# Routing stage on the Vector engine: paired fp16 parity codes, the rebuilt fill of `mt`, and the reordered position steps

A Trainium2 kernel in raw Bass, reviewed for correctness before it was run.

## The reference

~~~python
import numpy as np
import jax
import jax.numpy as jnp
def _softmax(x, axis=-1):
    return jax.nn.softmax(x, axis=axis)
def _gelu(x):
    return jax.nn.gelu(x, approximate=True)
def _silu(x):
    return jax.nn.silu(x)
def _sigmoid(x):
    return jax.nn.sigmoid(x)
def _layernorm(x, axis=-1, eps=1e-05):
    m = jnp.mean(x, axis=axis, keepdims=True)
    v = jnp.var(x, axis=axis, keepdims=True)
    return (x - m) / jnp.sqrt(v + eps)
def _scatter_add(tgt, idx, src, axis=0):
    return tgt.at[idx].add(src)
def _segment_sum(src, seg, n):
    return jax.ops.segment_sum(src, seg, n)
kernel_name = 'mk_adj_ffn_d2_adj_r2_75583d'
def setup_inputs(seed: int=0):
    np.random.seed(seed)
    _w = jnp.asarray
    def _rec_inputs():
        import jax
        import jax.numpy as jnp
        _gk = jax.random.key(seed)
        x = -8.015e-05 + 0.9999 * jax.random.normal(jax.random.fold_in(_gk, 1), (128, 128, 128), jnp.float32)
        _a = jax.random.bernoulli(jax.random.fold_in(_gk, 2), 0.125, (128, 128, 128))
        _a = jnp.logical_or(_a, jnp.swapaxes(_a, -1, -2))
        _a = jnp.logical_or(_a, jnp.eye(128, dtype=bool))
        _af = _a.astype(jnp.float32)
        _af = _af * jax.random.uniform(jax.random.fold_in(_gk, 3), (128, 128, 128), jnp.float32, 0.05, 0.999837)
        adj = _af
        _nm = jnp.ones((128, 128), dtype=bool)
        nodemask = jnp.where(_nm, 1.0, 0.0).astype(jnp.float32)
        return (x, adj, nodemask)
    x, adj, nodemask = _rec_inputs()
    def _L0_gnn_setup():
        import jax, jax.numpy as jnp
        import numpy as np
        GROUPS = [list(range(25)), [0, 1, 2, 3, 4, 5, 6, 7, 8], [0, 9, 10, 11, 12, 13, 14], [6, 7, 8, 12, 13, 14], [3, 4, 5, 9, 10, 11]]
        B, N, D_IN, D_HID = (4096, 25, 128, 256)
        def _graph_conv(x, adj, W, b):
            n = adj.shape[-1]
            A = adj + jnp.eye(n, dtype=adj.dtype)
            deg = jnp.sum(A, axis=-1)
            deg_safe = jnp.where(deg == 0, 1.0, deg)
            dinv = jnp.where(deg == 0, 0.0, deg_safe ** (-0.5))
            norm_adj = dinv[:, :, None] * A * dinv[:, None, :]
            support = jnp.einsum('bnd,de->bne', x, W)
            out = jnp.einsum('bnm,bme->bne', norm_adj, support) + b
            return jax.nn.relu(out)
        key = jax.random.key(seed)
        ks = jax.random.split(key, 7)
        s1 = float(np.sqrt(6.0 / (D_IN + D_HID)))
        s2 = float(np.sqrt(6.0 / (D_HID + D_IN)))
        return {'x': jax.random.normal(ks[0], (B, N, D_IN), dtype=jnp.float32), 'adj': jax.random.uniform(ks[1], (B, N, N), dtype=jnp.float32), 'W1': jax.random.uniform(ks[2], (5, D_IN, D_HID), jnp.float32, -s1, s1), 'b1': jnp.zeros((5, D_HID), dtype=jnp.float32), 'W2': jax.random.uniform(ks[3], (5, D_HID, D_IN), jnp.float32, -s2, s2), 'b2': jnp.zeros((5, D_IN), dtype=jnp.float32), 'fusion_w': jnp.ones((5,), dtype=jnp.float32)}
    _L0_gnn_all = _L0_gnn_setup()
    _L0_gnn_in = {k: v for k, v in _L0_gnn_all.items() if k in ('W1', 'b1', 'W2', 'b2', 'fusion_w')}
    del _L0_gnn_all
    def _L0_ffn_setup():
        import jax, jax.numpy as jnp
        import numpy as np
        B, S, D, H, E, K = (8, 4096, 128, 512, 8, 2)
        key = jax.random.key(seed)
        ks = jax.random.split(key, 7)
        s_in = 1.0 / np.sqrt(D)
        s_hid = 1.0 / np.sqrt(H)
        return {'x': jax.random.normal(ks[0], (B, S, D), dtype=jnp.float32), 'Wg': jax.random.uniform(ks[1], (E, D), jnp.float32, -s_in, s_in), 'bg': jax.random.uniform(ks[2], (E,), jnp.float32, -s_in, s_in), 'W1': jax.random.uniform(ks[3], (E, H, D), jnp.float32, -s_in, s_in), 'b1': jax.random.uniform(ks[4], (E, H), jnp.float32, -s_in, s_in), 'W2': jax.random.uniform(ks[5], (E, D, H), jnp.float32, -s_hid, s_hid), 'b2': jax.random.uniform(ks[6], (E, D), jnp.float32, -s_hid, s_hid)}
    _L0_ffn_all = _L0_ffn_setup()
    _L0_ffn_in = {k: v for k, v in _L0_ffn_all.items() if k in ('Wg', 'bg', 'W1', 'b1', 'W2', 'b2')}
    del _L0_ffn_all
    def _L1_gnn_setup():
        import jax, jax.numpy as jnp
        import numpy as np
        EPS = 1e-08
        key = jax.random.key(seed)
        kH, kA, kW = jax.random.split(key, 3)
        B, N, IN, OUT = (32, 256, 128, 128)
        H = jax.random.normal(kH, (B, N, IN), dtype=jnp.float32)
        A = jax.random.uniform(kA, (B, N, N), dtype=jnp.float32)
        mask = jnp.ones((B, N), dtype=jnp.float32)
        W = jax.random.normal(kW, (OUT, IN), dtype=jnp.float32) * (1.0 / np.sqrt(IN))
        b = jnp.zeros((OUT,), dtype=jnp.float32)
        return {'H': H, 'A': A, 'mask': mask, 'W': W, 'b': b}
    _L1_gnn_all = _L1_gnn_setup()
    _L1_gnn_in = {k: v for k, v in _L1_gnn_all.items() if k in ('W', 'b')}
    del _L1_gnn_all
    def _L1_ffn_setup():
        import jax, jax.numpy as jnp
        import numpy as np
        B, A = (2048, 8)
        IN, OUT = (128, 128)
        SH1, SH2 = (128, 128)
        EH1, EH2 = (128, 64)
        E, TOPK = (4, 2)
        def _shared_mlp(x, W1, b1, W2, b2, W3, b3):
            h = jax.nn.relu(x @ W1 + b1)
            h = jax.nn.relu(h @ W2 + b2)
            return h @ W3 + b3
        def _experts_mlp(x, eW1, eb1, eW2, eb2, eW3, eb3):
            h = jax.nn.relu(jnp.einsum('baf,efh->ebah', x, eW1) + eb1[:, None, None, :])
            h = jax.nn.relu(jnp.einsum('ebah,ehg->ebag', h, eW2) + eb2[:, None, None, :])
            o = jnp.einsum('ebag,ego->ebao', h, eW3) + eb3[:, None, None, :]
            return jnp.moveaxis(o, 0, -1)
        key = jax.random.key(seed)
        ks = jax.random.split(key, 16)
        s = 0.05
        return {'x': jax.random.normal(ks[0], (B, A, IN), jnp.float32), 'sW1': jax.random.normal(ks[1], (IN, SH1), jnp.float32) * s, 'sb1': jnp.zeros((SH1,), jnp.float32), 'sW2': jax.random.normal(ks[2], (SH1, SH2), jnp.float32) * s, 'sb2': jnp.zeros((SH2,), jnp.float32), 'sW3': jax.random.normal(ks[3], (SH2, OUT), jnp.float32) * s, 'sb3': jnp.zeros((OUT,), jnp.float32), 'eW1': jax.random.normal(ks[4], (E, IN, EH1), jnp.float32) * s, 'eb1': jnp.zeros((E, EH1), jnp.float32), 'eW2': jax.random.normal(ks[5], (E, EH1, EH2), jnp.float32) * s, 'eb2': jnp.zeros((E, EH2), jnp.float32), 'eW3': jax.random.normal(ks[6], (E, EH2, OUT), jnp.float32) * s, 'eb3': jnp.zeros((E, OUT), jnp.float32), 'gW': jax.random.normal(ks[7], (IN, E), jnp.float32) * s, 'gb': jnp.zeros((E,), jnp.float32)}
    _L1_ffn_all = _L1_ffn_setup()
    _L1_ffn_in = {k: v for k, v in _L1_ffn_all.items() if k in ('sW1', 'sb1', 'sW2', 'sb2', 'sW3', 'sb3', 'eW1', 'eb1', 'eW2', 'eb2', 'eW3', 'eb3', 'gW', 'gb')}
    del _L1_ffn_all
    return {'x': x, 'adj': adj, 'nodemask': nodemask, 'L0_gnn_W1': _L0_gnn_in['W1'], 'L0_gnn_b1': _L0_gnn_in['b1'], 'L0_gnn_W2': _L0_gnn_in['W2'], 'L0_gnn_b2': _L0_gnn_in['b2'], 'L0_gnn_fusion_w': _L0_gnn_in['fusion_w'], 'L0_ffn_Wg': _L0_ffn_in['Wg'], 'L0_ffn_bg': _L0_ffn_in['bg'], 'L0_ffn_W1': _L0_ffn_in['W1'], 'L0_ffn_b1': _L0_ffn_in['b1'], 'L0_ffn_W2': _L0_ffn_in['W2'], 'L0_ffn_b2': _L0_ffn_in['b2'], 'L1_gnn_W': _L1_gnn_in['W'], 'L1_gnn_b': _L1_gnn_in['b'], 'L1_ffn_sW1': _L1_ffn_in['sW1'], 'L1_ffn_sb1': _L1_ffn_in['sb1'], 'L1_ffn_sW2': _L1_ffn_in['sW2'], 'L1_ffn_sb2': _L1_ffn_in['sb2'], 'L1_ffn_sW3': _L1_ffn_in['sW3'], 'L1_ffn_sb3': _L1_ffn_in['sb3'], 'L1_ffn_eW1': _L1_ffn_in['eW1'], 'L1_ffn_eb1': _L1_ffn_in['eb1'], 'L1_ffn_eW2': _L1_ffn_in['eW2'], 'L1_ffn_eb2': _L1_ffn_in['eb2'], 'L1_ffn_eW3': _L1_ffn_in['eW3'], 'L1_ffn_eb3': _L1_ffn_in['eb3'], 'L1_ffn_gW': _L1_ffn_in['gW'], 'L1_ffn_gb': _L1_ffn_in['gb']}
def reference(x, adj, nodemask, L0_gnn_W1, L0_gnn_b1, L0_gnn_W2, L0_gnn_b2, L0_gnn_fusion_w, L0_ffn_Wg, L0_ffn_bg, L0_ffn_W1, L0_ffn_b1, L0_ffn_W2, L0_ffn_b2, L1_gnn_W, L1_gnn_b, L1_ffn_sW1, L1_ffn_sb1, L1_ffn_sW2, L1_ffn_sb2, L1_ffn_sW3, L1_ffn_sb3, L1_ffn_eW1, L1_ffn_eb1, L1_ffn_eW2, L1_ffn_eb2, L1_ffn_eW3, L1_ffn_eb3, L1_ffn_gW, L1_ffn_gb):
    import jax
    import jax.numpy as jnp
    def _L0_gnn_ref(x, adj, W1, b1, W2, b2, fusion_w):
        import jax, jax.numpy as jnp
        import numpy as np
        GROUPS = [list(range(25)), [0, 1, 2, 3, 4, 5, 6, 7, 8], [0, 9, 10, 11, 12, 13, 14], [6, 7, 8, 12, 13, 14], [3, 4, 5, 9, 10, 11]]
        B, N, D_IN, D_HID = (4096, 25, 128, 256)
        def _graph_conv(x, adj, W, b):
            n = adj.shape[-1]
            A = adj + jnp.eye(n, dtype=adj.dtype)
            deg = jnp.sum(A, axis=-1)
            deg_safe = jnp.where(deg == 0, 1.0, deg)
            dinv = jnp.where(deg == 0, 0.0, deg_safe ** (-0.5))
            norm_adj = dinv[:, :, None] * A * dinv[:, None, :]
            support = jnp.einsum('bnd,de->bne', x, W)
            out = jnp.einsum('bnm,bme->bne', norm_adj, support) + b
            return jax.nn.relu(out)
        norm_w = jax.nn.softmax(fusion_w)
        fused = jnp.zeros_like(x)
        for g, idx_list in enumerate(GROUPS):
            idx = jnp.asarray(idx_list)
            x_g = x[:, idx, :]
            adj_g = adj[:, idx][:, :, idx]
            h = _graph_conv(x_g, adj_g, W1[g], b1[g])
            out_g = _graph_conv(h, adj_g, W2[g], b2[g])
            fused = fused.at[:, idx, :].add(norm_w[g] * out_g)
        return fused
    def _L0_ffn_ref(x, Wg, bg, W1, b1, W2, b2):
        import jax, jax.numpy as jnp
        import numpy as np
        B, S, D, H, E, K = (8, 4096, 128, 512, 8, 2)
        gate_scores = jnp.einsum('bsd,ed->bse', x, Wg) + bg
        topk_scores, topk_idx = jax.lax.top_k(gate_scores, K)
        topk_probs = jax.nn.softmax(topk_scores, axis=-1)
        combine = jnp.sum(topk_probs[..., None] * jax.nn.one_hot(topk_idx, E, dtype=x.dtype), axis=-2)
        out = jnp.zeros_like(x)
        for e in range(E):
            h = jax.nn.relu(jnp.einsum('bsd,hd->bsh', x, W1[e]) + b1[e])
            y = jnp.einsum('bsh,dh->bsd', h, W2[e]) + b2[e]
            out = out + combine[..., e:e + 1] * y
        return out
    def _L1_gnn_ref(H, A, mask, W, b):
        import jax, jax.numpy as jnp
        import numpy as np
        EPS = 1e-08
        N = A.shape[-1]
        A_hat = A + jnp.eye(N, dtype=A.dtype)
        deg = A_hat.sum(axis=-1)
        dis = (deg + EPS) ** (-0.5)
        A_norm = dis[:, :, None] * A_hat * dis[:, None, :]
        H_lin = jnp.einsum('bni,oi->bno', H, W) + b
        out = jnp.einsum('bnm,bmo->bno', A_norm, H_lin)
        out = out * mask[:, :, None]
        return jax.nn.relu(out)
    def _L1_ffn_ref(x, sW1, sb1, sW2, sb2, sW3, sb3, eW1, eb1, eW2, eb2, eW3, eb3, gW, gb):
        import jax, jax.numpy as jnp
        import numpy as np
        B, A = (2048, 8)
        IN, OUT = (128, 128)
        SH1, SH2 = (128, 128)
        EH1, EH2 = (128, 64)
        E, TOPK = (4, 2)
        def _shared_mlp(x, W1, b1, W2, b2, W3, b3):
            h = jax.nn.relu(x @ W1 + b1)
            h = jax.nn.relu(h @ W2 + b2)
            return h @ W3 + b3
        def _experts_mlp(x, eW1, eb1, eW2, eb2, eW3, eb3):
            h = jax.nn.relu(jnp.einsum('baf,efh->ebah', x, eW1) + eb1[:, None, None, :])
            h = jax.nn.relu(jnp.einsum('ebah,ehg->ebag', h, eW2) + eb2[:, None, None, :])
            o = jnp.einsum('ebag,ego->ebao', h, eW3) + eb3[:, None, None, :]
            return jnp.moveaxis(o, 0, -1)
        all_out = _experts_mlp(x, eW1, eb1, eW2, eb2, eW3, eb3)
        shared = _shared_mlp(x, sW1, sb1, sW2, sb2, sW3, sb3)
        gates = jax.nn.softmax(x @ gW + gb, axis=-1)
        topv, topi = jax.lax.top_k(gates, TOPK)
        topw = jax.nn.softmax(topv, axis=-1)
        sel = jnp.take_along_axis(all_out, topi[:, :, None, :], axis=-1)
        gated = jnp.sum(sel * topw[:, :, None, :], axis=-1)
        return shared + gated
    x = x + _L0_gnn_ref(_layernorm(x, axis=-1), adj, L0_gnn_W1, L0_gnn_b1, L0_gnn_W2, L0_gnn_b2, L0_gnn_fusion_w)
    x = x + _L0_ffn_ref(_layernorm(x, axis=-1), L0_ffn_Wg, L0_ffn_bg, L0_ffn_W1, L0_ffn_b1, L0_ffn_W2, L0_ffn_b2)
    x = x + _L1_gnn_ref(_layernorm(x, axis=-1), adj, nodemask, L1_gnn_W, L1_gnn_b)
    x = x + _L1_ffn_ref(_layernorm(x, axis=-1), L1_ffn_sW1, L1_ffn_sb1, L1_ffn_sW2, L1_ffn_sb2, L1_ffn_sW3, L1_ffn_sb3, L1_ffn_eW1, L1_ffn_eb1, L1_ffn_eW2, L1_ffn_eb2, L1_ffn_eW3, L1_ffn_eb3, L1_ffn_gW, L1_ffn_gb)
    return x
_drawn_inputs = setup_inputs
def setup_inputs(seed=0):
    import zlib
    import numpy as np
    out = dict(_drawn_inputs(seed))
    spreads = {'L0_gnn_b1': (0.0, 0.78),
     'L0_gnn_b2': (0.0, 0.595),
     'L0_gnn_fusion_w': (1.0, 0.6),
     'L1_gnn_b': (0.0, 0.1),
     'L1_ffn_sb1': (0.0, 0.583),
     'L1_ffn_sb2': (0.0, 0.1),
     'L1_ffn_sb3': (0.0, 0.1),
     'L1_ffn_eb1': (0.0, 0.8),
     'L1_ffn_eb2': (0.0, 0.469),
     'L1_ffn_eb3': (0.0, 0.1),
     'L1_ffn_gb': (0.0, 0.351)}
    factors = {'L0_ffn_b1': 3.538, 'L0_ffn_b2': 2.67}
    for name, (base, spread) in spreads.items():
        noise = np.random.default_rng([zlib.crc32(name.encode()), seed]).standard_normal(out[name].shape)
        drawn = base * np.exp(spread * noise) if base else spread * noise
        out[name] = jnp.asarray(drawn.astype(out[name].dtype))
    for name, factor in factors.items():
        out[name] = (out[name] * factor).astype(out[name].dtype)
    return out
~~~

## The kernel before

This version passed the check below.

Parts that the change does not touch are left out, as marked.

~~~python
import numpy as np
import concourse.bass as bass
from concourse import mybir
from contextlib import ExitStack
F32 = mybir.dt.float32
F16 = mybir.dt.float16
F32R = mybir.dt.float32r
I32 = mybir.dt.int32
U16 = mybir.dt.uint16
ALU = mybir.AluOpType
ACT = mybir.ActivationFunctionType
AX = mybir.AxisListType
P = 128
B = 128
N = P
D = P
R = 4
W = R * P
GROUPS = [list(range(25)), [0, 1, 2, 3, 4, 5, 6, 7, 8], [0, 9, 10, 11, 12, 13, 14], [6, 7, 8, 12, 13, 14],
          [3, 4, 5, 9, 10, 11]]
GN = [len(g) for g in GROUPS]
GPT = [P // n for n in GN]
GB = [-(-(-(-B // k)) // R) for k in GPT]
GOFF = [sum(GN[:g]) for g in range(len(GROUPS))]
GR = sum(GN)
NG = max(GN)
NGB = sum(GB)
GHID = 256
E0 = 8
H0 = 512
HC = H0 // P
TILE = 512
NT = (2 * B * N + E0 * (TILE - 1)) // TILE
NTP = NT
TB = 8
MB = B // TB
AHEAD = 5
NCOL = NTP * R
WW = HC * P + HC * D
EW = WW + HC + 2
E1 = 4
KV = 97
GA = 5
GWID = GHID + 2 * D + 2 + D
BIG = -3.0e38
CODE = 1024
def consts():
# ... lines 48 to 55 left out
    b8 = (np.arange(E0)[None, :] < np.arange(E0)[:, None]).astype(np.float32)
    cf = np.concatenate([
        ident,
        np.broadcast_to(np.arange(E0, 0, -1, dtype=np.float32), (P, E0)),
# ... lines 60 to 72 left out
    for k in range(R):
        for e in range(E1):
            selp[k * E1 + e::R * E1, k, e // 2, (e % 2) * 64:(e % 2) * 64 + 64] = 1
    return cf, ch, sel, selp
CF_ID, CF_PRI, CF_B8, CF_J = 0, P, P + E0, P + E0 + E0 * E0
CF_C = CF_J + NTP
CF_Q = CF_C + B
CF_W = CF_Q + E0 + 2
CH_U, CH_1, CH_I, CH_H = 0, P, 2 * P, 3 * P
CH_W = 3 * P + NCOL
def build(nc, x_tok, x_grp, a_grp, w_grp, fus, wg, bg, w_exp, a_t, w_gcn, b_gcn, mask_t,
          w_s, b_s, e_w1, e_w2, e_w3, b_e, b_out, gw, gb, cf_d, ch_d, sel_d, selp_d, out):
    xln_d = nc.dram_tensor("xln_scratch", (B * N, D), F32, kind="Internal").ap()
    y_d = nc.dram_tensor("expert_rows_scratch", (NTP * TILE, D), F32, kind="Internal").ap()
    c_d = [nc.dram_tensor(f"group_rows_scratch{g}", (GB[g] * R * GPT[g] * GN[g], D), F32, kind="Internal").ap()
           for g in range(len(GROUPS))]
    top = ExitStack()
    with top:
        def alloc(ctx, name, shape, dt=F32):
            return ctx.enter_context(nc.sbuf_tensor(name, shape, dt))
        def bank(ctx, name, shape, dt=F32):
            return ctx.enter_context(nc.psum_tensor(name, shape, dt))
        def sem(name):
            return top.enter_context(nc.semaphore(name))
# ... lines 97 to 121 left out
        xtok = alloc(top, "xtok", [P, B, D])
        cf = alloc(top, "cf", [P, CF_W])
        ch = alloc(top, "ch", [P, CH_W], F16)
        mhalf = alloc(top, "mhalf", [P, 2 * R])
        ident = cf[:, CF_ID:CF_ID + P]
        pos_i = alloc(top, "pos_i", [P, 2, B], I32)
        dis = alloc(top, "dis", [P, B])
        ids = alloc(top, "ids", [P, NCOL], I32)
# ... lines 130 to 138 left out
        NC = 13
        lgp = top.enter_context(ExitStack())
        mask = [alloc(lgp, f"mask{k}", [P, B, E0], F16) for k in range(2)]
        mb = alloc(lgp, "mb", [P, B, E0], F16)
        dsum = alloc(lgp, "deg_sums", [P, R, N])
        deg = alloc(lgp, "deg", [P, N])
# ... lines 145 to 155 left out
        with ExitStack() as ctx:
            RG = 2 * R
            NB = B // RG
# ... lines 159 to 164 left out
            LAG = 8
# ... lines 166 to 253 left out
            TK = 12
# ... lines 255 to 259 left out
            TURNS = range(NB + 4 + LAG)
            with nc.Block() as block:
                @block.sync
                def _(sp):
# ... lines 264 to 293 left out
                    load(0)
                    sp.dma_start(cf[:, CF_ID:CF_ID + P], cf_d[:, CF_ID:CF_ID + P]).then_inc(id_loaded, 16)
                    sp.dma_start(fw[:, :], fus).then_inc(c_loaded, 16)
                    load(1)
                    sp.dma_start(cf[:, CF_ID + P:CF_W], cf_d[:, CF_ID + P:CF_W]).then_inc(rest_loaded, 16)
                    for t in TURNS:
                        i = t - LAG
# ... lines 301 to 334 left out
                def _(pool):
# ... lines 336 to 338 left out
                    pool.wait_ge(id_loaded, 16)
                    plus = ident.unsqueeze(1).to_broadcast([P, R, P])
                    def add(j):
                        pool.wait_ge(loaded[j % 2], 32 * (j // 2) + 32)
# ... lines 343 to 514 left out
                def _(dve):
                    nc.vector.memset(ones[:, :], 1.0).then_inc(set_, 1)
                    dve.sem_inc(os_ready, 1)
                    def fusion():
                        dve.wait_ge(c_loaded, 16)
                        nc.vector.reduce_max(fm[:, 0:1], fw[:, :], AX.X).then_inc(fus_s, 1)
                        dve.wait_ge(fus_s, 1)
                        nc.vector.tensor_scalar(fe[:, :], fw[:, :], fm[:, 0:1], None, ALU.subtract).then_inc(fus_s, 1)
                        dve.wait_ge(fus_exp, 1)
                        nc.vector.reduce_sum(fm[:, 1:2], fe[:, :], AX.X).then_inc(fus_s, 1)
# ... lines 525 to 529 left out
                        for g in range(len(GROUPS)):
                            a = sum(GB[:g])
                            last = nc.vector.tensor_copy(wb[:, a:a + GB[g]], fw[:, g:g + 1].to_broadcast([P, GB[g]]))
                        last.then_inc(fus_s, 1)
                        dve.wait_ge(fus_s, 6)
                    dve.sem_inc(lg_ready, 1)
                    pri = cf[:, CF_PRI:CF_PRI + E0].unsqueeze(1).to_broadcast([P, RG, E0])
                    def largest(dst, src):
                        return nc.vector.tensor_reduce(dst[:, :], src[:, :, :], AX.X, ALU.max)
                    def same(dst, src, v):
                        return nc.vector.tensor_tensor(dst, src[:, :, :],
                                                       v[:, :].unsqueeze(2).to_broadcast([P, RG, E0]), ALU.is_equal)
                    for t in TURNS:
                        p = t % 2
# ... lines 544 to 583 left out
                        if middle:
                            dve.wait_ge(y_done, t)
                            nc.vector.tensor_tensor(ys[:, :, :], p_y[:, :, :],
                                                    dinv[(t - 1) % GA][:, :].unsqueeze(2).to_broadcast([P, R, D]),
                                                    ALU.mult).then_inc(ys_ready, 1)
                        if second:
# ... lines 590 to 626 left out
                        if back:
                            dve.wait_ge(z_done, t - 1)
                            nc.vector.tensor_tensor(zs[:, :, :], p_z[:, :, :],
                                                    dinv[(t - 2) % GA][:, :].unsqueeze(2).to_broadcast([P, R, D]),
                                                    ALU.mult).then_inc(zs_ready, 1)
                        if search:
                            after(3)
                            step(largest(tv[2], wd))
                            m0 = mask[0][:, RG * c:RG * c + RG, :]
                            m1 = mask[1][:, RG * c:RG * c + RG, :]
                            after(4)
                            step(same(m0, wd, tv[2]))
# ... lines 639 to 642 left out
                        if search:
                            after(5)
                            step(nc.vector.scalar_tensor_tensor(lt[:, :, :], m0, BIG, lt[:, :, :],
                                                                ALU.mult, ALU.add))
                            after(6)
                            step(largest(tv[1], lt))
                            after(7)
                            step(same(wd[:, :, :], lt, tv[1]))
                        if back:
                            dve.wait_ge(o_done, t - 1)
                            dve.wait_ge(b2_s, t - 1)
                            dve.wait_ge(rows_stored[p], 16 * (t // 2) - 15)
                            for k in range(R):
                                last = nc.vector.scalar_tensor_tensor(os_[p][:, k, :], p_z[:, k, :],
                                                                      wdi[p][:, k:k + 1], b2w[p][:, :],
                                                                      ALU.mult, ALU.add)
                            last.then_inc(os_ready, 1)
                        if search:
                            after(8)
                            step(nc.vector.tensor_tensor(wd[:, :, :], wd[:, :, :], pri, ALU.mult))
                            nc.vector.tensor_tensor(dif[:, RG * c:RG * c + RG], tv[1][:, :], tv[0][:, :],
                                                    ALU.subtract)
                            after(9)
                            step(largest(tv[2], wd))
                        if logits:
                            dve.wait_ge(lg_done, c + 2)
                            dve.wait_ge(tk, TK * c + 8) if search else None
                            nc.vector.tensor_tensor(lt[:, :, :], p_lg.rearrange("p (b e) -> p b e", e=E0),
                                                    bgs[:, :].unsqueeze(1).to_broadcast([P, RG, E0]), ALU.add)\
                              .then_inc(lg_ready, 1)
                        if search:
                            after(10)
                            step(same(m1, wd, tv[2]))
                        if second:
                            dve.wait_ge(groot_done, b + 1)
                            nc.vector.scalar_tensor_tensor(gnb[u][:, :], gst[u][:, :, 1], -1.0, groot[u][:, :],
                                                           ALU.mult, ALU.mult).then_inc(gnb_ready, 1)
                        if search:
                            after(11)
                            step(nc.vector.tensor_tensor(mb[:, RG * c:RG * c + RG, :], m0, m1, ALU.add))
                        if W0 + 1 < t <= W0 + 1 + E0:
                            e = t - W0 - 2
                            dve.wait_ge(whi_ready, e + 1)
                            nc.vector.tensor_tensor(wlo[:, e, :], wall[:, e, 0:WW], whi[:, e, :].bitcast(F32),
                                                    ALU.subtract).then_inc(wlo_ready, 1)
        early.close()
        with ExitStack() as ctx:
            wide = alloc(ctx, "wide", [P, B, E0])
            dis_g = alloc(ctx, "dis_g", [P, N])
            tu = alloc(ctx, "tu", [P, B, E0], F16)
            cnt_i = alloc(ctx, "cnt_i", [P, E0], I32)
            ntl = alloc(ctx, "ntl", [P, E0])
            b8 = alloc(ctx, "b8", [P, E0, E0])
            base = alloc(ctx, "base", [P, E0])
            base4 = alloc(ctx, "base4", [P, E0], F16)
            end = alloc(ctx, "end", [P, E0])
            totx = alloc(ctx, "totx", [P, 2, 4 * E0], F16)
            bsel = alloc(ctx, "bsel", [P, E0])
            bq = alloc(ctx, "bq", [P, 1])
            win_i = alloc(ctx, "win_i", [P, MB], I32)
            neg_win = alloc(ctx, "neg_win", [P, MB])
            pos_f = alloc(ctx, "pos_f", [P, 2, B])
            lo_i = alloc(ctx, "lo_i", [P, 2, B], I32)
            par_i = alloc(ctx, "par_i", [P, 2, B], I32)
            lo2 = alloc(ctx, "lo2", [P, 2, B, 2], F16)
            part = [alloc(ctx, f"part{w}", [P, 2, B]) for w in range(2)]
            mt = alloc(ctx, "mt", [P, 2, B // 2, 8 * E0], F16)
            lc = [alloc(ctx, f"lc{p}", [P, 2, TB, P], F16) for p in range(2)]
            rows_ = [alloc(ctx, f"window_rows{p}", [P, P], F16) for p in range(2)]
            gap = [alloc(ctx, f"gap{p}", [P, NCOL], F16) for p in range(2)]
            oh = alloc(ctx, "oh", [P, MB, NCOL], F16)
            idh = alloc(ctx, "idh", [P, NCOL], F16)
            tge = alloc(ctx, "tge", [P, NTP, E0])
            p_rank = [bank(ctx, f"p_rank{h}", [P, B // 2, E0]) for h in range(2)]
            p_tot = bank(ctx, "p_tot", [P, 512])
            p_cnt = bank(ctx, "p_cnt", [P, 512])
            p_rows = [bank(ctx, f"p_rows{p}", [P, 512]) for p in range(2)]
            p_id = bank(ctx, "p_id", [P, 512])
            p_dis = bank(ctx, "p_dis", [P, 512])
            p_win = p_dis[:, 2 * P:2 * P + MB]
            s = sem("s_steps")
            exp_done = sem("s_exp_done")
            tot_done = sem("s_tot_done")
            tot_ready = sem("s_tot_ready")
            tu_ready = sem("s_tu_ready")
            cnt_done = sem("s_cnt_done")
            win_done = sem("s_win_done")
            base_ready = sem("s_base_ready")
            rank_done = sem("s_rank_done")
            pad_ready = sem("s_pad_ready")
            hot_ready = sem("s_hot_ready")
            rows_done = sem("s_rows_done")
            rows_ready = sem("s_rows_ready")
            win_ready = sem("s_win_ready")
            gap_ready = sem("s_gap_ready")
            gap_used = sem("s_gap_used")
            id_done = sem("s_id_done")
            dis_turned = sem("s_dis_turned")
            deg_safe = sem("s_deg_safe")
            dis_done = sem("s_dis_done")
            with nc.Block() as block:
                @block.gpsimd
                def _(pool):
                    pool.wait_ge(deg_safe, 1)
                    nc.gpsimd.tensor_tensor(dis_g[:, :], deg[:, :], mhalf[:, 0:1].to_broadcast([P, N]), ALU.pow)\
                      .then_inc(dis_done, 1)
                    pool.wait_ge(dis_done, 1)
                @block.scalar
                def _(act):
                    nc.scalar.activation(dif[:, :], dif[:, :], ACT.Exp).then_inc(exp_done, 1)
                    zero = ch[:, CH_I:CH_I + 2 * E0].unsqueeze(1).to_broadcast([P, B // 2, 2 * E0])
                    for k in range(2):
                        for h in range(2):
                            last = nc.scalar.activation(mt[:, k, :, 2 * E0 * (1 + h):2 * E0 * (1 + h) + 2 * E0],
                                                        zero, ACT.Copy, scale=0.0)
                    last.then_inc(pad_ready, 1)
                    def distance(m):
                        nc.scalar.activation(gap[m % 2][:, :], ch[:, CH_H:CH_H + NCOL], ACT.Abs,
                                             bias=neg_win[:, m:m + 1]).then_inc(gap_ready, 1)
                    def hot(m):
                        act.wait_ge(gap_ready, m + 1)
                        last = nc.scalar.activation(oh[:, m, :], gap[m % 2][:, :], ACT.Relu, scale=-1.0, bias=1.0)
                        if m + 2 < MB:
                            last.then_inc(gap_used, 1)
                            act.wait_ge(gap_used, m + 1)
                            distance(m + 2)
                    act.wait_ge(win_ready, 1)
                    for m in range(2):
                        distance(m)
                    for m in range(AHEAD):
                        hot(m)
# ... lines 774 to 782 left out
                def _(pe):
# ... lines 784 to 804 left out
                    for h in range(2):
                        nc.tensor.matmul(p_rank[h][:, :, :], ones16,
                                         base4[:, :].unsqueeze(1).to_broadcast([P, B // 2, E0]),
                                         start=False, stop=True).then_inc(rank_done, 1)
                    def place(m):
# ... lines 810 to 812 left out
                    pe.wait_ge(pad_ready, 1)
                    for m in range(MB):
                        if m == MB - 1:
                            pe.wait_ge(dis_done, 1)
                            nc.tensor.transpose(p_dis[:, 0:N], dis_g[:, :], ident).then_inc(dis_turned, 1)
                        pe.wait_ge(hot_ready, m + 1)
                        for j in range(4):
                            for h in range(2):
                                for k in range(2):
                                    last = nc.tensor.matmul(p_rows[m % 2][32 * j:32 * j + 32, 0:P],
                                                            mt[:, k, m * TB // 2 + j, 4 * E0 * h:4 * E0 * h + 4 * E0],
                                                            lc[m % 2][:, k, 2 * j + h, :],
                                                            start=(h == 0 and k == 0), stop=(h == 1 and k == 1))
                        last.then_inc(rows_done, 1)
                        if m >= 1:
                            place(m - 1)
                    place(MB - 1)
                @block.vector
                def _(dve):
                    count = [0]
                    def step(ins):
                        count[0] += 1
                        ins.then_inc(s, 1)
                        dve.wait_ge(s, count[0])
                    nc.vector.tensor_scalar(deg[:, :], deg[:, :], 1.0, 1e-8, ALU.add, ALU.add).then_inc(deg_safe, 1)
                    step(nc.vector.memset(totx[:, :, :], 0.0))
                    dve.wait_ge(tot_done, 1)
                    for h in range(2):
                        last = nc.vector.tensor_copy(
                            totx[:, h, 2 * E0 * h:2 * E0 * h + 2 * E0].rearrange("p (w e) -> p w e", e=E0),
                            p_tot[:, 0:E0].unsqueeze(1).to_broadcast([P, 2, E0]))
                    last.then_inc(tot_ready, 1)
                    nc.vector.tensor_tensor(tu[:, :, :], p_tot[:, 0:E0].unsqueeze(1).to_broadcast([P, B, E0]),
                                            ch[:, CH_U:CH_U + P].unsqueeze(2).to_broadcast([P, B, E0]), ALU.mult)\
                      .then_inc(tu_ready, 1)
                    dve.wait_ge(cnt_done, 1)
                    step(nc.vector.tensor_scalar(cnt_i[:, :], p_cnt[:, 0:E0], float(TILE - 1), None, ALU.add))
                    step(nc.vector.tensor_single_scalar(cnt_i[:, :], cnt_i[:, :], TILE.bit_length() - 1,
                                                        ALU.logical_shift_right))
                    step(nc.vector.tensor_copy(ntl[:, :], cnt_i[:, :]))
                    step(nc.vector.tensor_tensor(b8[:, :, :], ntl[:, :].unsqueeze(1).to_broadcast([P, E0, E0]),
                                                 cf[:, CF_B8:CF_B8 + E0 * E0].rearrange("p (a b) -> p a b", b=E0),
                                                 ALU.mult))
                    step(nc.vector.tensor_reduce(base[:, :], b8[:, :, :], AX.X, ALU.add))
                    nc.vector.tensor_scalar(base4[:, :], base[:, :], float(TILE // P), None, ALU.mult)\
                      .then_inc(base_ready, 1)
                    step(nc.vector.tensor_tensor(bsel[:, :], base[:, :], cf[:, CF_Q:CF_Q + E0], ALU.mult))
                    nc.vector.tensor_tensor(end[:, :], base[:, :], ntl[:, :], ALU.add)
                    step(nc.vector.tensor_reduce(bq[:, :], bsel[:, :], AX.X, ALU.add))
                    dve.wait_ge(win_done, 1)
                    step(nc.vector.tensor_scalar(win_i[:, :], p_win, bq[:, 0:1], cf[:, CF_Q + E0:CF_Q + E0 + 1],
                                                 ALU.add, ALU.add))
                    step(nc.vector.tensor_single_scalar(win_i[:, :], win_i[:, :], P.bit_length(),
                                                        ALU.logical_shift_right))
                    nc.vector.tensor_scalar(neg_win[:, :], win_i[:, :], -2.0, cf[:, CF_Q + E0 + 1:CF_Q + E0 + 2],
                                            ALU.mult, ALU.add).then_inc(win_ready, 1)
                    for k in range(2):
                        for h in range(2):
                            b = slice(h * B // 2, (h + 1) * B // 2)
                            if k == 0:
                                dve.wait_ge(rank_done, h + 1)
                            last = nc.vector.tensor_tensor(wide[:, b, :], mask[k][:, b, :], p_rank[h][:, :, :], ALU.mult)
                        step(last)
                        step(nc.vector.tensor_reduce(pos_f[:, k, :], wide[:, :, :], AX.X, ALU.add))
                    step(nc.vector.tensor_copy(pos_i[:, :, :], pos_f[:, :, :]))
                    nc.vector.tensor_single_scalar(lo_i[:, :, :], pos_i[:, :, :], P - 1, ALU.bitwise_and)
                    step(nc.vector.tensor_scalar(par_i[:, :, :], pos_i[:, :, :], P.bit_length() - 1, 1,
                                                 ALU.logical_shift_right, ALU.bitwise_and))
                    nc.vector.tensor_copy(lo2[:, :, :, :].rearrange("p k b d -> p (k b) d"),
                                          lo_i[:, :, :].rearrange("p k b -> p (k b)").unsqueeze(2)
                                          .to_broadcast([P, 2 * B, 2]))
                    code = cf[:, CF_C:CF_C + B].unsqueeze(1).to_broadcast([P, 2, B])
                    step(nc.vector.tensor_tensor(part[1][:, :, :], par_i[:, :, :], code, ALU.mult))
                    step(nc.vector.tensor_tensor(part[0][:, :, :], code, part[1][:, :, :], ALU.subtract))
                    used = mt[:, :, :, :].rearrange("p k i (q c) -> p k i q c", c=2 * E0)
                    for w in range(2):
                        for k in range(2):
                            nc.vector.tensor_tensor(
                                used[:, k, :, 0:4:3, E0 * w:E0 * w + E0],
                                mask[k][:, :, :].rearrange("p (i h) e -> p i h e", h=2),
                                part[w][:, k, :].rearrange("p (i h) -> p i h", h=2).unsqueeze(3)
                                .to_broadcast([P, B // 2, 2, E0]), ALU.mult)
                    iota = ch[:, CH_I:CH_I + P].rearrange("p (a d) -> p a d", d=2)
                    for m in range(MB):
                        if m >= 2:
                            dve.wait_ge(rows_done, m - 1)
                        for k in range(2):
                            last = nc.vector.tensor_tensor(
                                lc[m % 2][:, k, :, :].rearrange("p t (a d) -> p t a d", d=2),
                                iota.unsqueeze(1).to_broadcast([P, TB, P // 2, 2]),
                                lo2[:, k, TB * m:TB * m + TB, :].unsqueeze(2).to_broadcast([P, TB, P // 2, 2]),
                                ALU.is_equal)
                        last.then_inc(hot_ready, 1)
                    dve.wait_ge(dis_turned, 1)
                    nc.vector.tensor_copy(dis[:, :], p_dis[:, 0:N])
                    step(nc.vector.tensor_tensor(tge[:, :, :],
                                                 cf[:, CF_J:CF_J + NTP].unsqueeze(2).to_broadcast([P, NTP, E0]),
                                                 end[:, :].unsqueeze(1).to_broadcast([P, NTP, E0]), ALU.is_ge))
                    step(nc.vector.tensor_reduce(tex[:, :], tge[:, :, :], AX.X, ALU.add))
                    dve.wait_ge(id_done, MB)
                    step(nc.vector.tensor_copy(idh[:, :], p_id[:, 0:NCOL]))
                    step(nc.vector.tensor_scalar(ids[:, :], idh[:, :].bitcast(U16), float(-CODE), 0.0,
                                                 ALU.add, ALU.max))
        lgp.close()
        prob = alloc(top, "prob", [P, 2, B])
        texp = alloc(top, "texp", [P, NTP], I32)
        wgcn = alloc(top, "wgcn", [P, D])
        bgcn = alloc(top, "bgcn", [P, D])
        maskt = alloc(top, "maskt", [P, B])
        ws = alloc(top, "ws", [P, 3 * P])
        bs = alloc(top, "bs", [P, 2])
        w1 = alloc(top, "w1", [P, E1, P])
        w2 = alloc(top, "w2", [P, E1, P // 2])
        w3 = alloc(top, "w3", [P, 2, D])
        be = alloc(top, "be", [P, E1 + 2])
        vraw = alloc(top, "vraw", [KV, R, D])
        gws = alloc(top, "gws", [P, E1])
        gbs = alloc(top, "gbs", [P, E1])
        selraw = alloc(top, "selraw", [2 * R * E1, R, 2, P])
        with ExitStack() as ctx:
            wh = [alloc(ctx, f"wh{p}", [P, WW], F32R) for p in range(2)]
            wl = [alloc(ctx, f"wl{p}", [P, WW], F32R) for p in range(2)]
            bc = [alloc(ctx, f"bc{p}", [P, EW - WW]) for p in range(2)]
            xg = [alloc(ctx, f"exg{p}", [P, R, D]) for p in range(2)]
            xh = [alloc(ctx, f"exh{p}", [P, W], F32R) for p in range(2)]
            xl = [alloc(ctx, f"exl{p}", [P, W], F32R) for p in range(2)]
            hr = [alloc(ctx, f"ehr{k}", [P, W]) for k in range(2)]
            hh = alloc(ctx, "ehh", [P, HC, W], F32R)
            hl = alloc(ctx, "ehl", [P, HC, W], F32R)
            yt = [alloc(ctx, f"eyt{p}", [P, W]) for p in range(2)]
            yo = [alloc(ctx, f"eyo{p}", [P, R, D]) for p in range(2)]
            p_x = bank(ctx, "p_ex", [P, R, D])
            p_h = [bank(ctx, f"p_eh{c}", [P, W]) for c in range(HC)]
            p_y = [bank(ctx, f"p_ey{p}", [P, W]) for p in range(2)]
            p_yo = bank(ctx, "p_eyo", [P, R, D])
            cols1 = lambda c: slice(c * P, (c + 1) * P)
            cols2 = lambda c: slice(H0 + c * D, H0 + (c + 1) * D)
            w1_ready = sem("e_w1_ready")
            w2_ready = sem("e_w2_ready")
            gathered = pair("e_gathered")
            x_done = sem("e_x_done")
            xh_ready = sem("e_xh_ready")
            xl_ready = sem("e_xl_ready")
            h_done = sem("e_h_done")
            hr_ready = sem("e_hr_ready")
            hh_ready = sem("e_hh_ready")
            hl_ready = sem("e_hl_ready")
# ... lines 960 to 965 left out
            with nc.Block() as block:
# ... lines 967 to 1087 left out
                def _(dve):
# ... lines 1089 to 1103 left out
                    def x_lo(j, p):
                        dve.wait_ge(xh_ready, j + 1)
                        nc.vector.tensor_tensor(xl[p][:, :], p_x[:, :, :].rearrange("p r d -> p (r d)"),
                                                xh[p][:, :].bitcast(F32), ALU.subtract).then_inc(xl_ready, 1)
                    def h_lo(j, c):
                        dve.wait_ge(hh_ready, HC * j + c + 1)
                        nc.vector.tensor_tensor(hl[:, c, :], hr[c % 2][:, :], hh[:, c, :].bitcast(F32), ALU.subtract)\
                          .then_inc(hl_ready, 1)
                    def rows(j, p):
# ... lines 1113 to 1148 left out
        with ExitStack() as ctx:
            NB = B // R
# ... lines 1151 to 1187 left out
            p_out = bank(ctx, "p_out", [P, R, D])
            flat = lambda t: t[:, :, :].rearrange("p r d -> p (r d)")
            set_ = sem("l_set")
            v_s = sem("l_v_s")
# ... lines 1192 to 1229 left out
            SX = 17
            with nc.Block() as block:
# ... lines 1232 to 1249 left out
                def _(pool):
                    def rows(j, p, c, ks):
                        for k in ks:
                            pool.indirect_dma_start(
                                out=yg[p][:, c, k, :], out_offset=None, in_=y_d,
                                in_offset=bass.IndirectOffsetOnAxis(ap=pos_i[:, c, R * j + k:R * j + k + 1], axis=0))\
                                .then_inc(gathered[p], 16)
                    def roots(n, k):
# ... lines 1258 to 1440 left out
                def _(dve):
# ... lines 1442 to 1457 left out
                    for a, b in ((32, 64), (96, 97)):
                        hi = vout[a:b, :, :].bitcast(F32)
                        nc.vector.tensor_tensor(vout[a:b, :, :], vraw[a:b, :, :], hi, ALU.subtract)\
                          .then_inc(set_, 1)
                    dve.wait_ge(sum_done, 1)
                    nc.vector.tensor_tensor(wg1[:, :], bgcn[:, :], p_out[:, 0, :], ALU.subtract).then_inc(v_s, 1)
                    dve.wait_ge(v_s, 3)
                    nc.vector.scalar_tensor_tensor(wg1[:, :], wg1[:, :], 1.0 / D, wgcn[:, :], ALU.mult, ALU.add)\
# ... lines 1466 to 1468 left out
                    dve.wait_ge(w1_s, 1)
                    nc.vector.tensor_tensor(w1l[:, 0:E1, :], w1[:, :, :], w1h[:, 0:E1, :].bitcast(F32), ALU.subtract)
                    nc.vector.tensor_tensor(w1l[:, E1, :], ws[:, 0:P], w1h[:, E1, :].bitcast(F32), ALU.subtract)\
                      .then_inc(set_, 1)
                    pri = cf[:, CF_PRI + E0 - E1:CF_PRI + E0].unsqueeze(1).to_broadcast([P, R, E1])
                    over = lambda v: v[:, :].unsqueeze(2).to_broadcast([P, R, E1])
                    row = lambda b, r: xtok[:, bass.ds(R * b + r, 1), :].rearrange("p a d -> p (a d)")
                    def largest(src, v):
                        return nc.vector.tensor_reduce(v[:, :], src[:, :, :], AX.X, ALU.max)
# ... lines 1478 to 1481 left out
                    def body(i, p, complete, norm, aggregate, hidden, finish):
# ... lines 1483 to 1504 left out
                        if norm:
                            dve.wait_ge(a_loaded[q], 8 * i + 16 if p else 8 * i)
                            nc.vector.tensor_tensor(at[q][:, :, :], at[q][:, :, :],
                                                    ident.unsqueeze(1).to_broadcast([P, R, P]), ALU.add)\
                              .then_inc(a_ready, 1)
                            dve.wait_ge(x2_ready, 2 * j)
                            dve.sem_inc(passed, 1)
                            stats(j - 1, 0)
                        if hidden:
                            dve.wait_ge(x4h_ready, j - 2)
                            nc.vector.tensor_tensor(x4l[:, :], x4t[:, :], x4h[:, :].bitcast(F32), ALU.subtract)\
                              .then_inc(x4l_ready, 1)
                        if hidden:
                            dve.wait_ge(lg_done, j - 2)
                            router(nc.vector.tensor_tensor(sm[0][:, :, :],
                                                           p_lg[:, 0:R * E1].rearrange("p (r e) -> p r e", e=E1),
                                                           gbs[:, :].unsqueeze(1).to_broadcast([P, R, E1]), ALU.add))
                        if norm:
                            variance(j - 1, 0)
                        if hidden:
                            after(1)
                            router(largest(sm[0], sv[0]))
                            after(2)
                            nc.vector.tensor_tensor(sm[1][:, :, :], sm[0][:, :, :], over(sv[0]), ALU.subtract)\
                              .then_inc(d_ready, 1)
                        if finish:
                            dve.wait_ge(ct_done, j - 3)
                            nc.vector.tensor_tensor(cwd[:, :, :],
                                                    p_ta[0:2 * R * E1, 0, :].unsqueeze(1)
                                                    .to_broadcast([2 * R * E1, R, P]),
                                                    own[:, :].unsqueeze(2).to_broadcast([2 * R * E1, R, P]),
                                                    ALU.mult).then_inc(cwd_ready, 1)
                        if norm:
# ... lines 1538 to 1587 left out
                        if hidden:
# ... lines 1589 to 1595 left out
                            after(12)
                            nc.vector.tensor_tensor(sv[4][:, :], sv[3][:, :], sv[2][:, :], ALU.subtract)\
                              .then_inc(d_ready, 1)
                            router(same(sm[4], sm[2], sv[3]))
# ... lines 1600 to 1628 left out
                        if hidden:
# ... lines 1630 to 1635 left out
                            nc.vector.tensor_tensor(cws[:, 1, :, :], cw[:, :, :], cws[:, 0, :, :].bitcast(F32),
                                                    ALU.subtract).then_inc(cw_ready, 1)
                        if complete:
                            dve.wait_ge(gathered[p], 64 * i + 128)
# ... lines 1640 to 1647 left out
def layout(x, adj, nodemask, L0_gnn_W1, L0_gnn_b1, L0_gnn_W2, L0_gnn_b2, L0_gnn_fusion_w, L0_ffn_Wg, L0_ffn_bg,
# ... lines 1649 to 1651 left out
    f = np.float32
    every = lambda v, n=P: np.broadcast_to(v.reshape(1, -1), (n, v.size))
    x_grp = np.zeros((NGB, P, R, D), f)
    a_grp = np.zeros((NGB, P, R, P), f)
# ... lines 1656 to 1677 left out
    for k in range(R):
        for c in range(3):
            b_out[(c * R + k) * E1:(c * R + k + 1) * E1, k, :] = L1_ffn_eb3
        b_out[2 * 32, k, :] = b_out[3 * 32, k, :] = L1_ffn_sb3
    cf, ch, sel, selp = consts()
    return {
        "x_tok": x.transpose(1, 0, 2), "x_grp": x_grp, "a_grp": a_grp, "w_grp": w_grp,
# ... lines 1685 to 1691 left out
        "b_out": b_out, "gw": L1_ffn_gW, "gb": every(L1_ffn_gb),
        "cf_d": cf, "ch_d": ch, "sel_d": sel, "selp_d": selp,
    }
def kernel(**inputs):
# ... lines 1696 to 1699 left out
    for name, a in layout(**{k: np.asarray(v) for k, v in inputs.items()}).items():
        arrays["in_" + name] = np.ascontiguousarray(a)
        args.append(nc.dram_tensor("in_" + name, a.shape, mybir.dt.from_np(a.dtype), kind="ExternalInput").ap())
    out = nc.dram_tensor("out_0", (B, N, D), F32, kind="ExternalOutput").ap()
# ... lines 1704 to 1707 left out
~~~

## The change

The change stores the parity-selected token codes `part` as fp16, each value written twice side by side, so that the products filling `mt` read and write only 16-bit data with a unit-step innermost pair. This should let those `tensor_tensor` instructions run in the Vector engine's packed two-per-cycle mode. The fill is split by `h` so that every operand keeps three free dimensions. The position steps are reordered so that the parity chain is issued first, with the low-bits work (`lo_i`, `lo2`) placed around it.

~~~diff
--- before.py
+++ after.py
@@ -704,9 +704,9 @@
             pos_f = alloc(ctx, "pos_f", [P, 2, B])
             lo_i = alloc(ctx, "lo_i", [P, 2, B], I32)
             par_i = alloc(ctx, "par_i", [P, 2, B], I32)
             lo2 = alloc(ctx, "lo2", [P, 2, B, 2], F16)
-            part = [alloc(ctx, f"part{w}", [P, 2, B]) for w in range(2)]
+            part = [alloc(ctx, f"part{w}", [P, 2, B, 2], F16) for w in range(2)]
             mt = alloc(ctx, "mt", [P, 2, B // 2, 8 * E0], F16)
             lc = [alloc(ctx, f"lc{p}", [P, 2, TB, P], F16) for p in range(2)]
             rows_ = [alloc(ctx, f"window_rows{p}", [P, P], F16) for p in range(2)]
             gap = [alloc(ctx, f"gap{p}", [P, NCOL], F16) for p in range(2)]
@@ -874,25 +874,26 @@
                             last = nc.vector.tensor_tensor(wide[:, b, :], mask[k][:, b, :], p_rank[h][:, :, :], ALU.mult)
                         step(last)
                         step(nc.vector.tensor_reduce(pos_f[:, k, :], wide[:, :, :], AX.X, ALU.add))
                     step(nc.vector.tensor_copy(pos_i[:, :, :], pos_f[:, :, :]))
-                    nc.vector.tensor_single_scalar(lo_i[:, :, :], pos_i[:, :, :], P - 1, ALU.bitwise_and)
                     step(nc.vector.tensor_scalar(par_i[:, :, :], pos_i[:, :, :], P.bit_length() - 1, 1,
                                                  ALU.logical_shift_right, ALU.bitwise_and))
+                    nc.vector.tensor_single_scalar(lo_i[:, :, :], pos_i[:, :, :], P - 1, ALU.bitwise_and)
+                    twice = lambda t: t[:, :, :].unsqueeze(3).to_broadcast([P, 2, B, 2])
+                    code = cf[:, CF_C:CF_C + B].unsqueeze(1).unsqueeze(3).to_broadcast([P, 2, B, 2])
+                    step(nc.vector.tensor_tensor(part[1][:, :, :, :], twice(par_i), code, ALU.mult))
+                    step(nc.vector.tensor_tensor(part[0][:, :, :, :], code, part[1][:, :, :, :], ALU.subtract))
                     nc.vector.tensor_copy(lo2[:, :, :, :].rearrange("p k b d -> p (k b) d"),
                                           lo_i[:, :, :].rearrange("p k b -> p (k b)").unsqueeze(2)
                                           .to_broadcast([P, 2 * B, 2]))
-                    code = cf[:, CF_C:CF_C + B].unsqueeze(1).to_broadcast([P, 2, B])
-                    step(nc.vector.tensor_tensor(part[1][:, :, :], par_i[:, :, :], code, ALU.mult))
-                    step(nc.vector.tensor_tensor(part[0][:, :, :], code, part[1][:, :, :], ALU.subtract))
-                    used = mt[:, :, :, :].rearrange("p k i (q c) -> p k i q c", c=2 * E0)
+                    used = mt[:, :, :, :].rearrange("p k i (q w a d) -> p k i q w a d", q=4, w=2, d=2)
                     for w in range(2):
                         for k in range(2):
-                            nc.vector.tensor_tensor(
-                                used[:, k, :, 0:4:3, E0 * w:E0 * w + E0],
-                                mask[k][:, :, :].rearrange("p (i h) e -> p i h e", h=2),
-                                part[w][:, k, :].rearrange("p (i h) -> p i h", h=2).unsqueeze(3)
-                                .to_broadcast([P, B // 2, 2, E0]), ALU.mult)
+                            for h in range(2):
+                                nc.vector.tensor_tensor(
+                                    used[:, k, :, 3 * h, w, :, :],
+                                    mask[k][:, h:B:2, :].rearrange("p i (a d) -> p i a d", d=2),
+                                    part[w][:, k, h:B:2, :].unsqueeze(2).to_broadcast([P, B // 2, E0 // 2, 2]), ALU.mult)
                     iota = ch[:, CH_I:CH_I + P].rearrange("p (a d) -> p a d", d=2)
                     for m in range(MB):
                         if m >= 2:
                             dve.wait_ge(rows_done, m - 1)
~~~

## The check

The check is the build for the chip, then a run in the instruction-level simulator with its race detector on. The run must end, and the outputs must be finite and agree with the reference within bounds. The ways it can end:

A. it passes
B. a data race: two accesses to the same memory (SBUF, PSUM or DRAM) that nothing orders, a PSUM bank conflict among them
C. a semaphore race: a wait that different increments can meet, or an increment or clear that is not ordered with a wait and can change what the wait sees
D. deadlock or hang: instructions wait on each other for ever, whether the build finds the cycle, the simulator stops, or the run times out
E. NaN or inf turns up in an output or on the way
F. wrong values: finite, but they differ from the reference by more than the check allows
G. a read of memory that was never written or still holds another tile's data, or an access out of bounds
H. the build refuses the kernel: no space, an operand or instruction that the hardware rules do not allow, or a check of the builder such as low-precision accumulation
I. the chip stops the program with an error

## The review, before the run

**Shapes and layout of `mt`.** The row is `8 * E0` = 64 columns, split as q=4, w=2, a=4, d=2. The new column is 16q + 8w + 2a + d, which equals the old 16q + 8w + e. The old `0:4:3` chose q = 0 and 3, and the new `3 * h` chooses the same. `h:B:2` has 64 entries for either h and means b = 2i + h, as the old `(i h)` did. The ACT padding covers columns 16 to 47 (q = 1, 2), so it is still disjoint. Safe.

**Access-pattern rank.** The fill has free dimensions 64, 4, 2 on all three operands. `twice(par_i)` and `code` have 2, 128, 2 with zero steps. The `lc` build already used three free dimensions and broadcasts. Safe.

**Space.** `part` was 2·128·4 = 1024 bytes per partition and is now 2·128·2·2 = 1024. No change.

**Numerics.** `mt` was already fp16, and the final ids come from `idh[:, :].bitcast(U16)` less `CODE`. The codes must therefore already be exact fp16 values. `part[1]` is 0 or the code, and `code - part[1]` is then exactly the code or 0. The mask is 0 or 1. Values are unchanged.

**`par_i` and `part`.** `par_i` is stepped before `part[1]` reads it. `part[1]` is stepped before `part[0]`, and `part[0]` before the fill. Safe.

**`lo_i`.** It carries no increment, but `step(part[1])` follows it. That step's increment comes from a later instruction of the same in-order engine, and the wait on `s` follows, so `lo_i` is complete before `lo2` is copied. Safe.

**`mt` to PE.** The fill has no increment. The `hot_ready` increment sits on a later Vector instruction, and PE waits `hot_ready >= m + 1`. This is the ordering of the version that passed.

**Counts.** `step` counts its own calls, and the number of calls is unchanged. The `hot_ready`, `rows_done` and `pad_ready` counts are untouched. No new wait is introduced, so there is no deadlock.

**`lo2` to `lc`: the place that deserves the least trust.** The old order was the `lo2` copy, `step(part[1])`, `step(part[0])`, the fill, then `lc`. Those two steps were what completed `lo2` before `lc` read it, although neither names it.

The new order is `step(part[1])`, `step(part[0])`, the `lo2` copy, eight fill products, then `lc`. The copy has no `then_inc`. None of the eight products has one, and no `dve.wait_ge` stands among them.

In the loop, `if m >= 2: dve.wait_ge(rows_done, m - 1)` skips trips 0 and 1. The first `ALU.is_equal` products therefore read `lo2[:, k, 0:8, :]` and then `lo2[:, k, 8:16, :]` with no wait between writer and reader. The last `s` value waited for belongs to `part[0]`, which precedes the copy, so it says nothing about `lo2`.

From trip 2 the reads are covered. `rows_done >= 1` follows PE's wait on `hot_ready >= 1`, which follows the copy in Vector order.

Program order on one engine is not a visibility guarantee. The Trainium skill's "VectorE: DVE Perf Modes" page says the drain between Vector instructions does not make a read-after-write safe without a semaphore. It also records that one intervening instruction removed the stale read in its measurement. With eight between, stale data on the chip is unlikely, but a detector that builds order from semaphores has no edge here.

The surrounding Vector and ACT code treats same-engine hazards as needing a wait everywhere shown. The `step` helper does so, and so does ACT's `gap_used` wait before it rewrites `gap`. That suggests the check enforces the rule. The remaining doubt is whether the detector credits the distance of eight instructions.

**Uninitialised reads.** Every element of `lo2`, `part` and the used columns of `mt` is written. Safe if ordered.

Chances: A 21%, B 70%, C 1%, D 1%, E 1%, F 2%, G 1%, H 3%, I 0%.

Forecast: B

## The result

The version failed with a data race.

~~~text
RaceCondition: Single-core race (core 0)
READ(lo2) without proper synchronization with prior op WRITE(lo2) which is DVE instruction #672, but this READ is only synchronized with DVE instructions through #671.
Prior Instruction I-3820 : DVE TensorCopy wait:S[s_steps]>=18 out=[dt.float16@lo2_set:[[512, 128], [1, 512]]] in=[dt.int32@lo_i_set:[[256, 128], [1, 256], [0, 2]]] 
Current Instruction I-3829 : DVE TensorTensor out=[dt.float16@lc0_set:[[2048, 128], [1, 1024]]] in=[dt.float16@ch_set+256:[[668, 128], [0, 8], [1, 128]], dt.float16@lo2_set:[[512, 128], [2, 8], [0, 64], [1, 2]]] op=AluOpType.is_equal 
~~~

## The repair

A later version passed the same check. Against the failing version:

~~~diff
--- before.py
+++ after.py
@@ -875,22 +875,22 @@
                         step(last)
                         step(nc.vector.tensor_reduce(pos_f[:, k, :], wide[:, :, :], AX.X, ALU.add))
                     step(nc.vector.tensor_copy(pos_i[:, :, :], pos_f[:, :, :]))
                     step(nc.vector.tensor_scalar(par_i[:, :, :], pos_i[:, :, :], P.bit_length() - 1, 1,
                                                  ALU.logical_shift_right, ALU.bitwise_and))
                     nc.vector.tensor_single_scalar(lo_i[:, :, :], pos_i[:, :, :], P - 1, ALU.bitwise_and)
                     twice = lambda t: t[:, :, :].unsqueeze(3).to_broadcast([P, 2, B, 2])
                     code = cf[:, CF_C:CF_C + B].unsqueeze(1).unsqueeze(3).to_broadcast([P, 2, B, 2])
                     step(nc.vector.tensor_tensor(part[1][:, :, :, :], twice(par_i), code, ALU.mult))
-                    step(nc.vector.tensor_tensor(part[0][:, :, :, :], code, part[1][:, :, :, :], ALU.subtract))
                     nc.vector.tensor_copy(lo2[:, :, :, :].rearrange("p k b d -> p (k b) d"),
                                           lo_i[:, :, :].rearrange("p k b -> p (k b)").unsqueeze(2)
                                           .to_broadcast([P, 2 * B, 2]))
+                    step(nc.vector.tensor_tensor(part[0][:, :, :, :], code, part[1][:, :, :, :], ALU.subtract))
                     used = mt[:, :, :, :].rearrange("p k i (q w a d) -> p k i q w a d", q=4, w=2, d=2)
                     for w in range(2):
                         for k in range(2):
                             for h in range(2):
                                 nc.vector.tensor_tensor(
                                     used[:, k, :, 3 * h, w, :, :],
                                     mask[k][:, h:B:2, :].rearrange("p i (a d) -> p i a d", d=2),
                                     part[w][:, k, h:B:2, :].unsqueeze(2).to_broadcast([P, B // 2, E0 // 2, 2]), ALU.mult)
                     iota = ch[:, CH_I:CH_I + P].rearrange("p (a d) -> p a d", d=2)
~~~

## Which parts matter

Each of these was run through the same check:

- only the part of the repair at lines 884 to 884 (from `step(nc.vector.tensor_tensor(part[0][:, :, :, :], code, part[1][:, :, `) of the failing version: read memory that it had not written, or went out of bounds ("RuntimeError: Attempt to read data for sbuf tensor part0 (id: 106) accessed memory that's potentially conflicting with /   - xg1 (line 92, ")
- only the part of the repair at lines 888 to 888 (from `used = mt[:, :, :, :].rearrange("p k i (q w a d) -> p k i q w a d", q=`) of the failing version: passed the check

## Why

**The fault.** The change moved the copy that fills `lo2` behind `step(nc.vector.tensor_tensor(part[0][:, :, :, :], code, part[1][:, :, :, :], ALU.subtract))`. The copy carries no `then_inc`. Before the change it stood ahead of `step(part[1])` and `step(part[0])`. Each `step` increments `s` and waits for its own count, so either of those waits also covered the earlier copy. In the new order no such step follows the copy before `lc` is built.

**The numbers in the message.** The `step` calls in the printed Vector code run as follows:

- the memset of `totx` is 1
- the five steps on `cnt_i`, `ntl`, `b8` and `base` are 2 to 6
- `bsel` and `bq` are 7 and 8
- the two `win_i` steps are 9 and 10
- the `wide` and `pos_f` pairs are 11 to 14
- `pos_i` is 15, `par_i` 16, `part[1]` 17 and `part[0]` 18

The write is printed with `wait:S[s_steps]>=18`, which is the wait left behind by `step(part[0])`. So the last Vector instruction known to be complete is #671, `part[0]`, and the copy is #672. That is the gap the tool reports: synchronized "through #671", with the write at #672.

The instruction numbers agree. The copy is I-3820. The fill issues 2·2·2 = 8 products, I-3821 to I-3828, none with an increment and with no wait among them. I-3829 is the next instruction, the first `ALU.is_equal`. Its operands show the trip: it writes `lc0` at offset 0 and reads `lo2` at offset 0, which is m = 0, k = 0. It has no wait, because `if m >= 2: dve.wait_ge(rows_done, m - 1)` skips that trip.

By the code, k = 1 of that trip and both products of m = 1 are equally uncovered. The tool stopped at the first read, so the message does not show them.

**The repair.** It deletes `step(part[0])` ahead of the copy and puts it back behind the copy. The copy then lies between steps 17 and 18. The wait for 18 is met by an instruction later than the copy on the same engine, so `lo2` is complete before the fill and before `lc`.

The copy's own input stays ordered: `lo_i` is issued before `step(part[1])`, whose wait precedes the copy.

**What the runs of parts decide.** Only the inserted line is needed. With it alone, `part[0]` is computed twice with the same values, the second time behind the copy, and the check passes.

The deletion alone fails for another reason. Nothing then writes `part[0]`, and the fill reads bytes of it that were never written as `part0` and that the message ties to another tensor, `xg1`. The deletion therefore only removes the duplicate.

The inserted line orders the write and the read by a real wait. It is a cure and not a silencing of the check. With the deletion, the repair makes no more `step` calls than the code had before the change.

**What has nothing to do with it.** The fp16 pairs in `part`, the `twice` and `code` broadcasts, the new view `used`, the split of the fill over `h`, and the swap of `lo_i` with `par_i` all remain in the repaired version, which passes.

**Not settled.** Wrapping the `lo2` copy itself in `step` should serve as well, at the price of one more wait; not run. The runs do not show whether simulated values would have been wrong without the detector.

## On a chip

Harm on a chip is unlikely but not excluded. The Trainium skill's "VectorE: DVE Perf Modes" page says that order on the Vector engine does not by itself make a read-after-write safe, yet it measured that one intervening Vector instruction removed the stale read, and eight stand between here. No chip run of this kernel is shown.

## The review in hindsight

The review was right in the letter, the buffer and the pair of instructions. The deciding step was to list the old and new order around the `lo2` copy and to ask which wait had completed it: "Those two steps were what completed `lo2` before `lc` read it, although neither names it." It then checked that the copy has no `then_inc`, that the eight products have none, and that trips 0 and 1 skip the `rows_done` wait. The tool's message confirms this, with the copy waiting on count 18 and the read following eight products later.

Its open doubt, "whether the detector credits the distance of eight instructions", is closed by the run: it does not. The same reasoning applied to `lo_i`, covered by `step(part[1])`, held as well, since the repaired version keeps that order and passes. No real flaw shows.

## What to carry to other kernels

When instructions on one engine are reordered, check each instruction without its own increment and find the later increment and wait that used to complete it. A stepped neighbour may have been covering a write it never names. For two Vector instructions, check that some wait between the writer and the read rests, directly or through another engine, on an increment from the writer itself or from a later Vector compute instruction, or that an explicit drain stands between them. This does not carry over to DMAs in general, where a later transfer's increment need not cover an earlier transfer. Eight intervening instructions without a wait did not satisfy the race detector here, and a wait skipped on the first trips of a loop does not cover those trips.
